# A change to a kernel

A Trainium2 kernel in Tile for eight cores. Each change is traced through the code before it is run; then its result is given, and at the end why.

## The inputs

From the reference program:

~~~python
kernel_name = 'mk_vit_tower_cls_d1_tok_img1024_r4_2f946e'
~~~

The reference program's inputs, by name, type and shape, before any split over the cores:

~~~text
x: bfloat16 [64, 3, 96, 96]
cls_tok: bfloat16 [1, 1, 256]
L0_tok_W: bfloat16 [768, 256]
L0_tok_b: bfloat16 [256]
L0_attn_norm1_w: bfloat16 [256]
L0_attn_norm1_b: bfloat16 [256]
L0_attn_wq: bfloat16 [256, 256]
L0_attn_bq: bfloat16 [256]
L0_attn_wk: bfloat16 [256, 256]
L0_attn_bk: bfloat16 [256]
L0_attn_wv: bfloat16 [256, 256]
L0_attn_bv: bfloat16 [256]
L0_attn_wg: bfloat16 [256, 256]
L0_attn_bg: bfloat16 [256]
L0_attn_wo: bfloat16 [256, 256]
L0_attn_bo: bfloat16 [256]
L0_attn_gn_w: bfloat16 [256]
L0_attn_gn_b: bfloat16 [256]
L0_attn_norm2_w: bfloat16 [256]
L0_attn_norm2_b: bfloat16 [256]
L0_attn_w_in: bfloat16 [256, 1364]
L0_attn_b_in: bfloat16 [1364]
L0_attn_w_out: bfloat16 [682, 256]
L0_attn_b_out: bfloat16 [256]
L0_ffn_gate_w: bfloat16 [64, 256]
L0_ffn_gate_bias: bfloat16 [64]
L0_ffn_eg_w: bfloat16 [64, 128, 256]
L0_ffn_eu_w: bfloat16 [64, 128, 256]
L0_ffn_ed_w: bfloat16 [64, 256, 128]
L0_ffn_sg_w: bfloat16 [256, 256]
L0_ffn_su_w: bfloat16 [256, 256]
L0_ffn_sd_w: bfloat16 [256, 256]
~~~

## The kernel

This version passes the check below.

~~~python
import numpy as np
from concourse import bass, mybir
BF, F16, F32 = mybir.dt.bfloat16, mybir.dt.float16, mybir.dt.float32
ACT = mybir.ActivationFunctionType
ALU = mybir.AluOpType
AX = mybir.AxisListType
EPS = 1e-5
TILES = [(0, 111), (111, 111), (222, 74)]
FCH = [(j * 128, min(128, 682 - j * 128)) for j in range(6)]
T = 296
def input_shard_spec():
    return {"x": (("core_a", "core_b", "hbm"), None, None, None)}
def _consts():
    import ml_dtypes
    ident = np.eye(128, dtype=np.float32)
    gamma = 1.0 - 2.0 ** (-5.0 - np.arange(16))
    tok = np.arange(111)
    img, pos = tok // 37, tok % 37
    diff = pos[None, :] - pos[:, None]
    ok = (img[None, :] == img[:, None]) & (diff >= 0)
    D = np.zeros((128, 4, 2, 2, 111), np.float32)
    for r in range(4):
        for ch in range(2):
            for par in range(2):
                h = ch * 8 + r * 2 + par
                D[:111, r, ch, par, :] = np.where(ok, 0.25 * gamma[h] ** np.maximum(diff, 0), 0.0)
    ind = np.zeros((2, 111), np.float32)
    ind[0, pos == 0] = 1.0
    ind[1, pos != 0] = 1.0
    par = np.zeros((128, 2), np.float32)
    p = np.arange(128)
    par[(p // 16) % 2 == 0, 0] = 1.0
    par[(p // 16) % 2 == 1, 1] = 1.0
    bf = ml_dtypes.bfloat16
    return dict(identb=ident.astype(bf), identh=ident.astype(np.float16), identf=ident,
                D=D.reshape(128, -1).astype(np.float16), ind=ind.astype(bf), par=par)
def kernel(tc, ins, outs):
    nc = tc.nc
    out = outs[0]
    C = {k: nc.inline_tensor(v, name="cst_" + k) for k, v in _consts().items()}
    w = {k.replace("L0_attn_", "").replace("L0_ffn_", "").replace("L0_", ""): v for k, v in ins.items()}
    from contextlib import ExitStack
    with ExitStack() as es:
        cp = es.enter_context(tc.tile_pool(name="const", bufs=1))
        sp = es.enter_context(tc.tile_pool(name="work", bufs=1))
        def load(eng, shape, src, name, dt=BF):
            t = cp.tile(shape, dt, name=name)
            eng.dma_start(out=t[:], in_=src)
            return t
        xs = cp.tile([96, 3, 8, 96], BF, name="xs")
        xv = w["x"].rearrange("b c (g py) w -> c b g (py w)", py=8)
        for c in range(3):
            nc.sync.dma_start(out=xs[:, c].rearrange("p py w -> p (py w)"), in_=xv[c])
        identb = load(nc.scalar, [128, 128], C["identb"][:, :], "identb")
        identh = load(nc.scalar, [128, 128], C["identh"][:, :], "identh", F16)
        identf = load(nc.scalar, [128, 128], C["identf"][:, :], "identf", F32)
        tokw = load(nc.scalar, [128, 6, 256], w["tok_W"].rearrange("(k p) e -> p k e", p=128), "tokw")
        ind = load(nc.scalar, [2, 111], C["ind"][:, :], "ind")
        par = load(nc.scalar, [128, 2], C["par"][:, :], "par", F32)
        clsb = cp.tile([2, 256], BF, name="clsb")
        nc.scalar.dma_start(out=clsb[0:1, :], in_=w["cls_tok"].rearrange("a b e -> (a b) e"))
        nc.scalar.dma_start(out=clsb[1:2, :], in_=w["tok_b"][None, :])
        vecs = cp.tile([32, 128], BF, name="vecs")
        nc.gpsimd.memset(vecs[:], 0.0)
        VI = {}
        row = 0
        for k in ["norm1_w", "norm1_b", "norm2_w", "norm2_b", "bq", "bk", "bg", "gn_w", "gn_b"]:
            nc.gpsimd.dma_start(out=vecs[row:row + 2, :], in_=w[k].rearrange("(a p) -> a p", p=128))
            VI[k] = row
            row += 2
        for k, off in (("bu", 0), ("bgg", 682)):
            nc.gpsimd.dma_start(out=vecs[row:row + 5, :], in_=w["b_in"][off:off + 640].rearrange("(a p) -> a p", p=128))
            nc.gpsimd.dma_start(out=vecs[row + 5:row + 6, 0:42], in_=w["b_in"][off + 640:off + 682][None, :])
            VI[k] = row
            row += 6
        rows = cp.tile([1, 3, 256], BF, name="rows")
        for i, k in enumerate(["bv", "bo", "b_out"]):
            nc.gpsimd.dma_start(out=rows[:, i, :], in_=w[k][None, :])
        W = {}
        for k in ["wq", "wk", "wv", "wg"]:
            W[k] = load(nc.sync, [128, 2, 256], w[k].rearrange("(k p) e -> p k e", p=128), k)
        Dm = load(nc.sync, [128, 4, 444], C["D"][:, :].rearrange("p (r f) -> p r f", r=4), "Dm", F16)
        W["wo"] = load(nc.sync, [128, 2, 256], w["wo"].rearrange("(k p) e -> p k e", p=128), "wo")
        w_in = load(nc.sync, [128, 2, 1364], w["w_in"].rearrange("(k p) e -> p k e", p=128), "w_in")
        w_out = cp.tile([128, 6, 256], BF, name="w_out")
        nc.sync.dma_start(out=w_out[:, 0:5, :], in_=w["w_out"][0:640, :].rearrange("(k p) e -> p k e", p=128))
        nc.sync.dma_start(out=w_out[0:42, 5, :], in_=w["w_out"][640:682, :])
        gw = load(nc.sync, [64, 256], w["gate_w"][:, :], "gw")
        gbias = cp.tile([128, 64], BF, name="gbias")
        nc.sync.dma_start(out=gbias[:], in_=w["gate_bias"][None, :].broadcast_to([128, 64]))
        gb32 = cp.tile([128, 64], F32, name="gb32")
        nc.gpsimd.tensor_scalar(gb32[:], gbias[:], 0.5, None, op0=ALU.add)
        epst = cp.tile([128, 2], F32, name="epst")
        nc.vector.memset(epst[:, 0:1], EPS)
        nc.vector.memset(epst[:, 1:2], EPS * EPS)
        onesr = cp.tile([1, 128], BF, name="onesr")
        nc.gpsimd.memset(onesr[:], 1.0)
        with tc.tile_pool(name="ps1", bufs=2, space=bass.MemoryType.PSUM) as ps, \
                tc.tile_pool(name="psa", bufs=1, space=bass.MemoryType.PSUM) as psa, \
                tc.tile_pool(name="wk", bufs=3) as wk:
            vps = ps.tile([128, 32], BF, tag="tr")
            nc.tensor.transpose(vps[:], vecs[:], identb[0:32, 0:32])
            vec = cp.tile([128, 32], F32, name="vec")
            nc.vector.tensor_copy(vec[:], vps[:])
            V = lambda k, j=0: vec[:, VI[k] + j:VI[k] + j + 1]
            gps = ps.tile([128, 2, 64], BF, tag="tr")
            for ch in range(2):
                nc.tensor.transpose(gps[:, ch, :], gw[:, ch * 128:(ch + 1) * 128], identb[0:64, 0:64])
            gT = cp.tile([128, 2, 64], BF, name="gT")
            nc.vector.tensor_copy(gT[:], gps[:])
            wvc = cp.tile([128, 2, 256], F16, name="wvc")
            mwv = cp.tile([128, 32], F32, name="mwv")
            nc.vector.tensor_reduce(mwv[:], W["wv"][:].rearrange("p k (h d) -> p (k h) d", d=16), AX.X, ALU.add)
            nc.vector.scalar_tensor_tensor(
                wvc[:].rearrange("p k (h d) -> p (k h) d", d=16), mwv[:].unsqueeze(2).broadcast_to([128, 32, 16]), -1.0 / 16,
                W["wv"][:].rearrange("p k (h d) -> p (k h) d", d=16), op0=ALU.mult, op1=ALU.add)
            bvc = cp.tile([1, 256], F16, name="bvc")
            mbv = cp.tile([1, 16], F32, name="mbv")
            bvv = rows[:, 0, :].rearrange("p (h d) -> p h d", d=16)
            nc.vector.tensor_reduce(mbv[:], bvv, AX.X, ALU.add)
            nc.vector.scalar_tensor_tensor(bvc[:].rearrange("p (h d) -> p h d", d=16), mbv[:].unsqueeze(2).broadcast_to([1, 16, 16]),
                                           -1.0 / 16, bvv, op0=ALU.mult, op1=ALU.add)
            pT = sp.tile([128, 6, 8, 37], BF, name="pT")
            nc.gpsimd.memset(pT[:, :, :, 0:1], 0.0)
            xr = sp.tile([96, 3, 6, 8, 16], BF, name="xr")
            for c in range(3):
                src = xs[:, c].rearrange("p py (gw px) -> p gw py px", px=16)
                (nc.vector.tensor_copy, nc.scalar.copy, nc.gpsimd.tensor_copy)[c](xr[:, c], src)
            for c in range(3):
                pp = ps.tile([128, 6, 96], BF, tag="tr")
                for g in range(6):
                    nc.tensor.transpose(pp[:, g, :], xr[:, c, g].rearrange("p py px -> p (py px)"), identb[0:96, 0:96])
                for half in range(2):
                    dst = pT[:, c * 2 + half, :, 1:37].rearrange("p b (gh gw) -> p gw b gh", gw=6)
                    src = pp[:].rearrange("p gw (b gh ph) -> p ph gw b gh", b=8, gh=6)[:, half]
                    (nc.vector.tensor_copy if half else nc.scalar.copy)(dst, src)
            def stats(src, n, tag):
                st = wk.tile([128, 6], F32, tag="st")
                mv = wk.tile([128, 2], F32, tag="mv" + tag)
                rs = wk.tile([128, 1], F32, tag="rs" + tag)
                nc.vector.bn_stats(st[:n], src)
                nc.vector.bn_aggr(mv[:n], st[:n])
                nc.scalar.activation(rs[:n], mv[:n, 1:2], ACT.Sqrt, bias=epst[:n, 0:1])
                nc.vector.reciprocal(rs[:n], rs[:n])
                return mv, rs
            hs, x0, xnT = [], [], sp.tile([128, 2, T], F16, name="xnT")
            def transpose_affine(z, n, t0, dst, kw, kb):
                tp = ps.tile([128, 2, 112], F16, tag="tr")
                for ch in range(2):
                    nc.tensor.transpose(tp[:, ch, :n], z[:n, ch * 128:(ch + 1) * 128], identh[0:n, 0:n])
                if kw is None:
                    nc.vector.tensor_copy(dst[:, :, t0:t0 + n], tp[:, :, :n])
                    return
                nc.scalar.activation(dst[:, 0, t0:t0 + n], tp[:, 0, :n], ACT.Identity, bias=V(kb, 0), scale=V(kw, 0))
                nc.vector.tensor_scalar(dst[:, 1, t0:t0 + n], tp[:, 1, :n], V(kw, 1), V(kb, 1), op0=ALU.mult, op1=ALU.add)
            for i, (t0, n) in enumerate(TILES):
                hp = ps.tile([128, 256], F32, tag="mm")
                pv = pT[:].rearrange("p k b t -> p k (b t)")
                nc.tensor.matmul(hp[:n], ind[:, :n], clsb[:], start=True, stop=False)
                for kc in range(6):
                    nc.tensor.matmul(hp[:n], pv[:, kc, t0:t0 + n], tokw[:, kc, :], start=False, stop=kc == 5)
                mv, rs = stats(hp[:n], n, "a")
                h = sp.tile([128, 256], F32, name=f"h{i}")
                nc.scalar.copy(h[:n], hp[:n])
                xx = sp.tile([128, 256], F32, name=f"x0{i}")
                nc.vector.tensor_scalar(xx[:n], hp[:n], mv[:n, 0:1], rs[:n], op0=ALU.subtract, op1=ALU.mult)
                v2 = wk.tile([128, 1], F32, tag="v2")
                nc.scalar.activation(v2[:n], mv[:n, 1:2], ACT.Sqrt, bias=epst[:n, 1:2], scale=1.0 + EPS)
                nc.vector.reciprocal(v2[:n], v2[:n])
                z = wk.tile([128, 256], F16, tag="z")
                nc.vector.tensor_scalar(z[:n], hp[:n], mv[:n, 0:1], v2[:n], op0=ALU.subtract, op1=ALU.mult)
                hs.append(h)
                x0.append(xx)
                transpose_affine(z, n, t0, xnT, "norm1_w", "norm1_b")
            qT = sp.tile([128, 2, T], F16, name="qT")
            kT = [sp.tile([128, 2, T], F16, name=f"kT{j}") for j in range(2)]
            gate = sp.tile([128, 2, T], F16, name="gate")
            gateb = sp.tile([128, 2, T], F16, name="gateb")
            for ch in range(2):
                m = slice(ch * 128, ch * 128 + 128)
                q = ps.tile([128, T], F32, tag="mm")
                for k in range(2):
                    nc.tensor.matmul(q[:], W["wq"][:, k, m], xnT[:, k, :], start=k == 0, stop=k == 1)
                nc.scalar.activation(qT[:, ch, :], q[:], ACT.Identity, bias=V("bq", ch))
                kk = ps.tile([128, T], F32, tag="mm")
                for k in range(2):
                    nc.tensor.matmul(kk[:], W["wk"][:, k, m], xnT[:, k, :], start=k == 0, stop=k == 1)
                for j in range(2):
                    nc.vector.tensor_scalar(kT[j][:, ch, :], kk[:], V("bk", ch), par[:, j:j + 1], op0=ALU.add, op1=ALU.mult)
            vs = []
            for i, (t0, n) in enumerate(TILES):
                vp = ps.tile([128, 256], F32, tag="mm")
                nc.tensor.matmul(vp[:n], onesr[:, :n], bvc[:], start=True, stop=False)
                for k in range(2):
                    nc.tensor.matmul(vp[:n], xnT[:, k, t0:t0 + n], wvc[:, k, :], start=False, stop=k == 1)
                v = sp.tile([128, 256], F16, name=f"v{i}")
                nc.scalar.copy(v[:n], vp[:n])
                vs.append(v)
            for ch in range(2):
                m = slice(ch * 128, ch * 128 + 128)
                gp = ps.tile([128, T], F32, tag="mm")
                for k in range(2):
                    nc.tensor.matmul(gp[:], W["wg"][:, k, m], xnT[:, k, :], start=k == 0, stop=k == 1)
                nc.scalar.activation(gate[:, ch, :], gp[:], ACT.Silu, bias=V("bg", ch))
                nc.gpsimd.tensor_scalar(gateb[:, ch, :], gate[:, ch, :], V("gn_b", ch), None, op0=ALU.mult)
            x2T = sp.tile([128, 2, T], F16, name="x2T")
            r1 = []
            for i, (t0, n) in enumerate(TILES):
                sT = wk.tile([128, 4, 4, 111], F16, tag="sT")
                for r in range(4):
                    sps = psa.tile([128, 4, 111], F32, tag=f"s{r}")
                    for ch in range(2):
                        for j in range(2):
                            nc.tensor.matmul(sps[:n, ch * 2 + j, :n], kT[j][r * 32:r * 32 + 32, ch, t0:t0 + n],
                                             qT[r * 32:r * 32 + 32, ch, t0:t0 + n], start=True, stop=True)
                    nc.vector.tensor_tensor(sT[:n, r, :, :n], sps[:n, :, :n],
                                            Dm[:n, r, :].rearrange("p (a q) -> p a q", a=4)[:, :, :n], op=ALU.mult)
                rp = ps.tile([128, 256], F32, tag="mm")
                for hd in range(16):
                    ch, r, j = hd // 8, (hd % 8) // 2, hd % 2
                    nc.tensor.matmul(rp[:n, hd * 16:hd * 16 + 16], sT[:n, r, ch * 2 + j, :n], vs[i][:n, hd * 16:hd * 16 + 16],
                                     start=True, stop=True)
                sq = wk.tile([128, 256], F32, tag="sq")
                nc.scalar.activation(sq[:n], rp[:n], ACT.Square, scale=0.25)
                var = wk.tile([128, 16], F32, tag="var")
                nc.vector.tensor_reduce(var[:n], sq[:n].rearrange("p (h d) -> p h d", d=16), AX.X, ALU.add)
                nc.scalar.activation(var[:n], var[:n], ACT.Sqrt, bias=epst[:n, 0:1])
                nc.vector.reciprocal(var[:n], var[:n])
                gn = wk.tile([128, 256], F16, tag="z")
                nc.vector.tensor_tensor(gn[:n].rearrange("p (h d) -> p h d", d=16), rp[:n].rearrange("p (h d) -> p h d", d=16),
                                        var[:n].unsqueeze(2).broadcast_to([n, 16, 16]), op=ALU.mult)
                tp = ps.tile([128, 2, 112], F16, tag="tr")
                mT = wk.tile([128, 2, 111], F16, tag="mT")
                for ch in range(2):
                    nc.tensor.transpose(tp[:, ch, :n], gn[:n, ch * 128:(ch + 1) * 128], identh[0:n, 0:n])
                    nc.vector.scalar_tensor_tensor(mT[:, ch, :n], tp[:, ch, :n], V("gn_w", ch), gate[:, ch, t0:t0 + n],
                                                   op0=ALU.mult, op1=ALU.mult)
                ap_ = ps.tile([128, 256], F32, tag="mm")
                nc.tensor.matmul(ap_[:n], onesr[:, :n], rows[:, 1, :], start=True, stop=False)
                for ch in range(2):
                    nc.tensor.matmul(ap_[:n], gateb[:, ch, t0:t0 + n], W["wo"][:, ch, :], start=False, stop=False)
                for ch in range(2):
                    nc.tensor.matmul(ap_[:n], mT[:, ch, :n], W["wo"][:, ch, :], start=False, stop=ch == 1)
                x1 = wk.tile([128, 256], F32, tag="x1")
                nc.vector.tensor_tensor(x1[:n], ap_[:n], x0[i][:n], op=ALU.add)
                rr = sp.tile([128, 256], F32, name=f"r1{i}")
                nc.gpsimd.tensor_tensor(rr[:n], x1[:n], hs[i][:n], op=ALU.add)
                r1.append(rr)
                mv, rs = stats(x1[:n], n, "b")
                z = wk.tile([128, 256], F16, tag="z")
                nc.vector.tensor_scalar(z[:n], x1[:n], mv[:n, 0:1], rs[:n], op0=ALU.subtract, op1=ALU.mult)
                transpose_affine(z, n, t0, x2T, "norm2_w", "norm2_b")
        h2 = [sp.tile([128, 256], F32, name=f"h2{i}") for i in range(3)]
        xT = sp.tile([128, 2, T], F16, name="xT")
        combT = sp.tile([64, T], F16, name="combT")
        with tc.tile_pool(name="psf", bufs=2, space=bass.MemoryType.PSUM) as pf, \
                tc.tile_pool(name="pso", bufs=1, space=bass.MemoryType.PSUM) as po, \
                tc.tile_pool(name="wf", bufs=3) as wf:
            ops = [po.tile([128, 256], F32, name=f"o{i}") for i in range(3)]
            for i, (t0, n) in enumerate(TILES):
                nc.tensor.matmul(ops[i][:n], onesr[:, :n], rows[:, 2, :], start=True, stop=False)
            for j, (f0, fn) in enumerate(FCH):
                up = pf.tile([128, T], F32, tag="u")
                gp = pf.tile([128, T], F32, tag="g")
                for k in range(2):
                    nc.tensor.matmul(up[:fn], w_in[:, k, f0:f0 + fn], x2T[:, k, :], start=k == 0, stop=k == 1)
                for k in range(2):
                    nc.tensor.matmul(gp[:fn], w_in[:, k, 682 + f0:682 + f0 + fn], x2T[:, k, :], start=k == 0, stop=k == 1)
                s = wf.tile([128, T], F16, tag="s")
                nc.scalar.activation(s[:fn], up[:fn], ACT.Silu, bias=V("bu", j)[:fn])
                f = wf.tile([128, T], F16, tag="f")
                nc.vector.scalar_tensor_tensor(f[:fn], gp[:fn], V("bgg", j)[:fn], s[:fn], op0=ALU.add, op1=ALU.mult)
                for i, (t0, n) in enumerate(TILES):
                    nc.tensor.matmul(ops[i][:n], f[:fn, t0:t0 + n], w_out[:fn, j, :], start=False, stop=j == 5)
            for i, (t0, n) in enumerate(TILES):
                nc.vector.tensor_tensor(h2[i][:n], ops[i][:n], r1[i][:n], op=ALU.add)
                st = wf.tile([128, 6], F32, tag="st")
                mv = wf.tile([128, 2], F32, tag="mv")
                rs = wf.tile([128, 1], F32, tag="rs")
                nc.vector.bn_stats(st[:n], h2[i][:n])
                nc.vector.bn_aggr(mv[:n], st[:n])
                nc.scalar.activation(rs[:n], mv[:n, 1:2], ACT.Sqrt, bias=epst[:n, 0:1])
                nc.vector.reciprocal(rs[:n], rs[:n])
                z = wf.tile([128, 256], F16, tag="z")
                nc.vector.tensor_scalar(z[:n], h2[i][:n], mv[:n, 0:1], rs[:n], op0=ALU.subtract, op1=ALU.mult)
                tp = pf.tile([128, 2, 112], F16, tag="u")
                for ch in range(2):
                    nc.tensor.transpose(tp[:, ch, :n], z[:n, ch * 128:(ch + 1) * 128], identh[0:n, 0:n])
                nc.scalar.copy(xT[:, :, t0:t0 + n], tp[:, :, :n])
                lp = pf.tile([128, 64], F32, tag="g")
                for ch in range(2):
                    nc.tensor.matmul(lp[:n], xT[:, ch, t0:t0 + n], gT[:, ch, :], start=ch == 0, stop=ch == 1)
                sc = wf.tile([128, 64], F32, tag="sc")
                nc.scalar.activation(sc[:n], lp[:n], ACT.Tanh, scale=0.5)
                nc.vector.scalar_tensor_tensor(sc[:n], sc[:n], 0.5, gb32[:n], op0=ALU.mult, op1=ALU.add)
                gs = wf.tile([128, 8], F32, tag="gs")
                nc.vector.tensor_reduce(gs[:n], sc[:n].rearrange("p (g e) -> p g e", e=8), AX.X, ALU.max)
                m8 = wf.tile([128, 8], F32, tag="m8")
                nc.vector.max(m8[:n], gs[:n])
                nc.vector.tensor_scalar(gs[:n], gs[:n], m8[:n, 3:4], None, op0=ALU.is_ge)
                nc.vector.tensor_tensor(sc[:n].rearrange("p (g e) -> p g e", e=8), sc[:n].rearrange("p (g e) -> p g e", e=8),
                                        gs[:n].unsqueeze(2).broadcast_to([n, 8, 8]), op=ALU.mult)
                t8 = wf.tile([128, 8], F32, tag="t8")
                nc.vector.max(t8[:n], sc[:n])
                sm = wf.tile([128, 1], F32, tag="sm")
                nc.vector.tensor_reduce(sm[:n], t8[:n, 0:6], AX.X, ALU.add)
                nc.vector.tensor_scalar(sm[:n], sm[:n], 1e-8, None, op0=ALU.add)
                nc.vector.reciprocal(sm[:n], sm[:n])
                cw = wf.tile([128, 64], F32, tag="cw")
                nc.vector.tensor_scalar(cw[:n], sc[:n], sm[:n], None, op0=ALU.mult)
                comb = wf.tile([128, 64], F16, tag="comb")
                nc.vector.scalar_tensor_tensor(comb[:n], sc[:n], t8[:n, 5:6], cw[:n], op0=ALU.is_ge, op1=ALU.mult)
                ctp = pf.tile([64, 112], F16, tag="g")
                nc.tensor.transpose(ctp[:, :n], comb[:n, :], identh[0:n, 0:n])
                nc.scalar.copy(combT[:, t0:t0 + n], ctp[:, :n])
        fin = sp.tile([128, 3, 256], BF, name="fin")
        nc.gpsimd.memset(fin[:], 0.0)
        combB = sp.tile([128, 64, T], F16, name="combB")
        with tc.tile_pool(name="pb", bufs=4, space=bass.MemoryType.PSUM) as pb:
            for e in range(64):
                cb = pb.tile([128, T], F32, tag="cb")
                nc.tensor.matmul(cb[:], identh[0:64, e:e + 1].broadcast_to([64, 128]), combT[:], start=True, stop=True)
                if e % 2:
                    nc.vector.tensor_copy(combB[:, e, :], cb[:])
                else:
                    nc.scalar.copy(combB[:, e, :], cb[:])
        with tc.tile_pool(name="pm", bufs=2, space=bass.MemoryType.PSUM) as pm, \
                tc.tile_pool(name="py", bufs=1, space=bass.MemoryType.PSUM) as py, \
                tc.tile_pool(name="wm", bufs=3) as wm:
            yp = [py.tile([128, 256], F32, name=f"y{i}") for i in range(3)]
            for e in range(66):
                wn = wm.tile([128, 3, 256], BF, tag="wn")
                if e < 64:
                    nc.sync.dma_start(out=wn[:, 0, :], in_=w["eg_w"][e])
                    nc.sync.dma_start(out=wn[:, 1, :], in_=w["eu_w"][e])
                    nc.sync.dma_start(out=wn[:, 2, :].rearrange("p (k i) -> p k i", k=2), in_=w["ed_w"][e].rearrange("(k p) i -> p k i", p=128))
                else:
                    c = e - 64
                    nc.sync.dma_start(out=wn[:, 0, :], in_=w["sg_w"][c * 128:c * 128 + 128, :])
                    nc.sync.dma_start(out=wn[:, 1, :], in_=w["su_w"][c * 128:c * 128 + 128, :])
                    nc.sync.dma_start(out=wn[:, 2, :].rearrange("p (k i) -> p k i", k=2),
                                      in_=w["sd_w"][:, c * 128:c * 128 + 128].rearrange("(k p) i -> p k i", p=128))
                wp = py.tile([128, 6, 128], BF, tag="wp")
                for b in range(6):
                    nc.tensor.transpose(wp[:, b, :], wn[:].rearrange("p a f -> p (a f)")[:, b * 128:b * 128 + 128], identb[:])
                wt = wm.tile([128, 6, 128], BF, tag="wt")
                nc.vector.tensor_copy(wt[:, 0:3], wp[:, 0:3])
                nc.scalar.copy(wt[:, 3:6], wp[:, 3:6])
                gp = pm.tile([128, T], F32, tag="g")
                up = pm.tile([128, T], F32, tag="u")
                for k in range(2):
                    nc.tensor.matmul(gp[:], wt[:, k, :], xT[:, k, :], start=k == 0, stop=k == 1)
                for k in range(2):
                    nc.tensor.matmul(up[:], wt[:, 2 + k, :], xT[:, k, :], start=k == 0, stop=k == 1)
                s = wm.tile([128, T], F16, tag="s")
                nc.scalar.activation(s[:], gp[:], ACT.Silu)
                mm = wm.tile([128, T], F16, tag="mm")
                if e < 64:
                    uc = wm.tile([128, T], F16, tag="uc")
                    nc.vector.tensor_tensor(uc[:], up[:], combB[:, e, :], op=ALU.mult)
                    nc.vector.tensor_tensor(mm[:], uc[:], s[:], op=ALU.mult)
                else:
                    nc.vector.tensor_tensor(mm[:], up[:], s[:], op=ALU.mult)
                wd = wt[:, 4:6, :].rearrange("p k h -> p (k h)")
                for i, (t0, n) in enumerate(TILES):
                    nc.tensor.matmul(yp[i][:n], mm[:, t0:t0 + n], wd, start=e == 0, stop=e == 65)
            for i, (t0, n) in enumerate(TILES):
                nc.vector.tensor_tensor(fin[:n, i, :], yp[i][:n], h2[i][:n], op=ALU.add)
        every = sp.tile([128, 8, 768], BF, name="every")
        with tc.collective(replica_groups=[list(range(8))], shared_outs=[every[:]], sems=1) as cc:
            (recv,) = cc.sems
            cc.remote_dma_broadcast_einops(every[:], fin[:].rearrange("p t d -> p (t d)"), remote_sem=recv, repeat="R p f -> S p R f")
            cc.wait_inc(recv, 16, acquire=[every[:]])
        ov = out.rearrange("(r i) n d -> (i n) r d", r=8)
        for i, (t0, n) in enumerate(TILES):
            (nc.sync, nc.scalar, nc.gpsimd)[i].dma_start(out=ov[t0:t0 + n], in_=every[:n, :, i * 256:(i + 1) * 256])
~~~

## The check

Each version is built for the chip and then run in the instruction-level simulator with its race detector on. The run must end, and the outputs must be finite and agree with the reference within bounds. A version can fail by a data race, a semaphore race, a deadlock, NaN or inf, wrong values, a read of memory that it has not written, or a refusal by the build. The simulator fills memory that was never written with NaN and refuses most reads of bytes that still belong to an earlier tile. Tile gives a tile its slot at its first write; tiles of one tag take their slots in the order in which the code first writes them, while other ready work may be reordered; a deadlock over slots is found when the kernel is built.

## Change 1, to the kernel above

~~~diff
--- before.py
+++ after.py
@@ -5,11 +5,13 @@
 ALU = mybir.AluOpType
 AX = mybir.AxisListType
 EPS = 1e-5
-TILES = [(0, 111), (111, 111), (222, 74)]
+TILES = [(0, 111), (112, 111), (224, 74)]
 FCH = [(j * 128, min(128, 682 - j * 128)) for j in range(6)]
-T = 296
+T = 298
 def input_shard_spec():
-    return {"x": (("core_a", "core_b", "hbm"), None, None, None)}
+    ax = ("core_a", "core_b", "hbm")
+    return {"x": (ax, None, None, None), "L0_ffn_eg_w": (ax, None, None), "L0_ffn_eu_w": (ax, None, None),
+            "L0_ffn_ed_w": (ax, None, None)}
 def _consts():
     import ml_dtypes
     ident = np.eye(128, dtype=np.float32)
@@ -32,8 +34,11 @@
     par[(p // 16) % 2 == 0, 0] = 1.0
     par[(p // 16) % 2 == 1, 1] = 1.0
     bf = ml_dtypes.bfloat16
-    return dict(identb=ident.astype(bf), identh=ident.astype(np.float16), identf=ident,
-                D=D.reshape(128, -1).astype(np.float16), ind=ind.astype(bf), par=par)
+    e64 = np.arange(64, dtype=np.float32)
+    lists = np.concatenate([(e64[:, None] < e64[None, :]).astype(np.float32), np.ones((64, 64), np.float32), e64[:, None]], 1)
+    iot = np.concatenate([np.tile(e64[None, :], (64, 1)), e64[:, None]], 1)
+    return dict(identb=ident.astype(bf), identh=ident.astype(np.float16),
+                D=D.reshape(128, -1).astype(np.float16), ind=ind.astype(bf), par=par, lists=lists.astype(bf), iot=iot)
 def kernel(tc, ins, outs):
     nc = tc.nc
     out = outs[0]
@@ -53,7 +58,6 @@
             nc.sync.dma_start(out=xs[:, c].rearrange("p py w -> p (py w)"), in_=xv[c])
         identb = load(nc.scalar, [128, 128], C["identb"][:, :], "identb")
         identh = load(nc.scalar, [128, 128], C["identh"][:, :], "identh", F16)
-        identf = load(nc.scalar, [128, 128], C["identf"][:, :], "identf", F32)
         tokw = load(nc.scalar, [128, 6, 256], w["tok_W"].rearrange("(k p) e -> p k e", p=128), "tokw")
         ind = load(nc.scalar, [2, 111], C["ind"][:, :], "ind")
         par = load(nc.scalar, [128, 2], C["par"][:, :], "par", F32)
@@ -88,6 +92,18 @@
         gw = load(nc.sync, [64, 256], w["gate_w"][:, :], "gw")
         gbias = cp.tile([128, 64], BF, name="gbias")
         nc.sync.dma_start(out=gbias[:], in_=w["gate_bias"][None, :].broadcast_to([128, 64]))
+        lists = load(nc.sync, [64, 129], C["lists"][:, :], "lists")
+        iot = load(nc.sync, [64, 65], C["iot"][:, :], "iot", F32)
+        wsn = cp.tile([128, 2, 3, 256], BF, name="wsn")
+        nc.sync.dma_start(out=wsn[:, :, 0, :], in_=w["sg_w"].rearrange("(c p) h -> p c h", p=128))
+        nc.sync.dma_start(out=wsn[:, :, 1, :], in_=w["su_w"].rearrange("(c p) h -> p c h", p=128))
+        for c in range(2):
+            nc.sync.dma_start(out=wsn[:, c, 2, :].rearrange("p (k i) -> p k i", k=2),
+                              in_=w["sd_w"][:, c * 128:c * 128 + 128].rearrange("(p k) i -> p k i", k=2))
+        wen = cp.tile([128, 8, 3, 256], BF, name="wen", tag="big")
+        nc.sync.dma_start(out=wen[:, :, 0, :], in_=w["eg_w"].rearrange("l i h -> i l h"))
+        nc.sync.dma_start(out=wen[:, :, 1, :], in_=w["eu_w"].rearrange("l i h -> i l h"))
+        nc.sync.dma_start(out=wen[:, :, 2, :], in_=w["ed_w"].rearrange("l (p k) i -> p l (k i)", k=2))
         gb32 = cp.tile([128, 64], F32, name="gb32")
         nc.gpsimd.tensor_scalar(gb32[:], gbias[:], 0.5, None, op0=ALU.add)
         epst = cp.tile([128, 2], F32, name="epst")
@@ -95,15 +111,16 @@
         nc.vector.memset(epst[:, 1:2], EPS * EPS)
         onesr = cp.tile([1, 128], BF, name="onesr")
         nc.gpsimd.memset(onesr[:], 1.0)
-        with tc.tile_pool(name="ps1", bufs=2, space=bass.MemoryType.PSUM) as ps, \
-                tc.tile_pool(name="psa", bufs=1, space=bass.MemoryType.PSUM) as psa, \
-                tc.tile_pool(name="wk", bufs=3) as wk:
-            vps = ps.tile([128, 32], BF, tag="tr")
+        with tc.tile_pool(name="psA", bufs=2, space=bass.MemoryType.PSUM) as pab, \
+                tc.tile_pool(name="psS", bufs=1, space=bass.MemoryType.PSUM) as psS, \
+                tc.tile_pool(name="wk", bufs=2) as wk:
+            ps = psa = pf = po = pab
+            vps = ps.tile([128, 32], BF, tag="A", name="pA")
             nc.tensor.transpose(vps[:], vecs[:], identb[0:32, 0:32])
             vec = cp.tile([128, 32], F32, name="vec")
             nc.vector.tensor_copy(vec[:], vps[:])
             V = lambda k, j=0: vec[:, VI[k] + j:VI[k] + j + 1]
-            gps = ps.tile([128, 2, 64], BF, tag="tr")
+            gps = ps.tile([128, 2, 64], BF, tag="A", name="pA")
             for ch in range(2):
                 nc.tensor.transpose(gps[:, ch, :], gw[:, ch * 128:(ch + 1) * 128], identb[0:64, 0:64])
             gT = cp.tile([128, 2, 64], BF, name="gT")
@@ -127,7 +144,7 @@
                 src = xs[:, c].rearrange("p py (gw px) -> p gw py px", px=16)
                 (nc.vector.tensor_copy, nc.scalar.copy, nc.gpsimd.tensor_copy)[c](xr[:, c], src)
             for c in range(3):
-                pp = ps.tile([128, 6, 96], BF, tag="tr")
+                pp = ps.tile([128, 6, 96], BF, tag="A", name="pA")
                 for g in range(6):
                     nc.tensor.transpose(pp[:, g, :], xr[:, c, g].rearrange("p py px -> p (py px)"), identb[0:96, 0:96])
                 for half in range(2):
@@ -143,9 +160,14 @@
                 nc.scalar.activation(rs[:n], mv[:n, 1:2], ACT.Sqrt, bias=epst[:n, 0:1])
                 nc.vector.reciprocal(rs[:n], rs[:n])
                 return mv, rs
-            hs, x0, xnT = [], [], sp.tile([128, 2, T], F16, name="xnT")
+            def padded(name):
+                t = sp.tile([128, 2, T], F16, name=name)
+                nc.gpsimd.memset(t[:, :, 111:112], 0.0)
+                nc.gpsimd.memset(t[:, :, 223:224], 0.0)
+                return t
+            hs, x0, xnT = [], [], padded("xnT")
             def transpose_affine(z, n, t0, dst, kw, kb):
-                tp = ps.tile([128, 2, 112], F16, tag="tr")
+                tp = ps.tile([128, 2, 112], F16, tag="A", name="pA")
                 for ch in range(2):
                     nc.tensor.transpose(tp[:, ch, :n], z[:n, ch * 128:(ch + 1) * 128], identh[0:n, 0:n])
                 if kw is None:
@@ -154,15 +176,15 @@
                 nc.scalar.activation(dst[:, 0, t0:t0 + n], tp[:, 0, :n], ACT.Identity, bias=V(kb, 0), scale=V(kw, 0))
                 nc.vector.tensor_scalar(dst[:, 1, t0:t0 + n], tp[:, 1, :n], V(kw, 1), V(kb, 1), op0=ALU.mult, op1=ALU.add)
             for i, (t0, n) in enumerate(TILES):
-                hp = ps.tile([128, 256], F32, tag="mm")
+                hp = ps.tile([128, 256], F32, tag="B", name="pB")
                 pv = pT[:].rearrange("p k b t -> p k (b t)")
                 nc.tensor.matmul(hp[:n], ind[:, :n], clsb[:], start=True, stop=False)
                 for kc in range(6):
-                    nc.tensor.matmul(hp[:n], pv[:, kc, t0:t0 + n], tokw[:, kc, :], start=False, stop=kc == 5)
+                    nc.tensor.matmul(hp[:n], pv[:, kc, i * 111:i * 111 + n], tokw[:, kc, :], start=False, stop=kc == 5)
                 mv, rs = stats(hp[:n], n, "a")
                 h = sp.tile([128, 256], F32, name=f"h{i}")
                 nc.scalar.copy(h[:n], hp[:n])
-                xx = sp.tile([128, 256], F32, name=f"x0{i}")
+                xx = sp.tile([128, 256], F32, name=f"x0{i}", tag=f"x0{i}")
                 nc.vector.tensor_scalar(xx[:n], hp[:n], mv[:n, 0:1], rs[:n], op0=ALU.subtract, op1=ALU.mult)
                 v2 = wk.tile([128, 1], F32, tag="v2")
                 nc.scalar.activation(v2[:n], mv[:n, 1:2], ACT.Sqrt, bias=epst[:n, 1:2], scale=1.0 + EPS)
@@ -172,24 +194,48 @@
                 hs.append(h)
                 x0.append(xx)
                 transpose_affine(z, n, t0, xnT, "norm1_w", "norm1_b")
+            wsT = sp.tile([128, 2, 6, 128], BF, name="wsT")
+            weT = sp.tile([128, 8, 6, 128], BF, name="weT")
+            wall = sp.tile([128, 8, 8, 768], BF, name="wall")
+            def prep(src, dst, q):
+                wp = psS.tile([128, 6, 128], BF, tag=f"S{q % 4}", name="wp")
+                sv = src.rearrange("p a f -> p (a f)")
+                for b in range(6):
+                    nc.tensor.transpose(wp[:, b, :], sv[:, b * 128:b * 128 + 128], identb[:])
+                e1, e2 = (nc.vector.tensor_copy, nc.scalar.copy) if q % 2 else (nc.scalar.copy, nc.vector.tensor_copy)
+                e1(dst[:, 0:4], wp[:, 0:4])
+                e2(dst[:, 4:6].rearrange("p a f -> p (a f)").rearrange("p (h k) -> p k h", k=2), wp[:, 4:6])
+            def weights_prep():
+                for pc in range(4):
+                    for l in (2 * pc, 2 * pc + 1):
+                        prep(wen[:, l], weT[:, l], l)
+                    dst = wall[:, :, 2 * pc:2 * pc + 2, :].rearrange("p r l f -> p r (l f)")
+                    with tc.collective(replica_groups=[list(range(8))], shared_outs=[dst], sems=1) as cc:
+                        (recv,) = cc.sems
+                        cc.remote_dma_broadcast_einops(dst, weT[:, 2 * pc:2 * pc + 2].rearrange("p l a f -> p (l a f)"),
+                                                       remote_sem=recv, repeat="R p f -> S p R f")
+                        cc.wait_inc(recv, 16, acquire=[dst])
+                for c in range(2):
+                    prep(wsn[:, c], wsT[:, c], c)
+            weights_prep()
             qT = sp.tile([128, 2, T], F16, name="qT")
             kT = [sp.tile([128, 2, T], F16, name=f"kT{j}") for j in range(2)]
             gate = sp.tile([128, 2, T], F16, name="gate")
             gateb = sp.tile([128, 2, T], F16, name="gateb")
             for ch in range(2):
                 m = slice(ch * 128, ch * 128 + 128)
-                q = ps.tile([128, T], F32, tag="mm")
+                q = ps.tile([128, T], F32, tag="B", name="pB")
                 for k in range(2):
                     nc.tensor.matmul(q[:], W["wq"][:, k, m], xnT[:, k, :], start=k == 0, stop=k == 1)
                 nc.scalar.activation(qT[:, ch, :], q[:], ACT.Identity, bias=V("bq", ch))
-                kk = ps.tile([128, T], F32, tag="mm")
+                kk = ps.tile([128, T], F32, tag="B", name="pB")
                 for k in range(2):
                     nc.tensor.matmul(kk[:], W["wk"][:, k, m], xnT[:, k, :], start=k == 0, stop=k == 1)
                 for j in range(2):
                     nc.vector.tensor_scalar(kT[j][:, ch, :], kk[:], V("bk", ch), par[:, j:j + 1], op0=ALU.add, op1=ALU.mult)
             vs = []
             for i, (t0, n) in enumerate(TILES):
-                vp = ps.tile([128, 256], F32, tag="mm")
+                vp = ps.tile([128, 256], F32, tag="B", name="pB")
                 nc.tensor.matmul(vp[:n], onesr[:, :n], bvc[:], start=True, stop=False)
                 for k in range(2):
                     nc.tensor.matmul(vp[:n], xnT[:, k, t0:t0 + n], wvc[:, k, :], start=False, stop=k == 1)
@@ -198,24 +244,24 @@
                 vs.append(v)
             for ch in range(2):
                 m = slice(ch * 128, ch * 128 + 128)
-                gp = ps.tile([128, T], F32, tag="mm")
+                gp = ps.tile([128, T], F32, tag="B", name="pB")
                 for k in range(2):
                     nc.tensor.matmul(gp[:], W["wg"][:, k, m], xnT[:, k, :], start=k == 0, stop=k == 1)
                 nc.scalar.activation(gate[:, ch, :], gp[:], ACT.Silu, bias=V("bg", ch))
                 nc.gpsimd.tensor_scalar(gateb[:, ch, :], gate[:, ch, :], V("gn_b", ch), None, op0=ALU.mult)
-            x2T = sp.tile([128, 2, T], F16, name="x2T")
+            x2T = padded("x2T")
             r1 = []
             for i, (t0, n) in enumerate(TILES):
-                sT = wk.tile([128, 4, 4, 111], F16, tag="sT")
+                sT = wk.tile([128, 4, 4, 111], F16, tag="sT", bufs=2)
                 for r in range(4):
-                    sps = psa.tile([128, 4, 111], F32, tag=f"s{r}")
+                    sps = psS.tile([128, 4, 111], F32, tag=f"S{r}", name="sps")
                     for ch in range(2):
                         for j in range(2):
                             nc.tensor.matmul(sps[:n, ch * 2 + j, :n], kT[j][r * 32:r * 32 + 32, ch, t0:t0 + n],
                                              qT[r * 32:r * 32 + 32, ch, t0:t0 + n], start=True, stop=True)
                     nc.vector.tensor_tensor(sT[:n, r, :, :n], sps[:n, :, :n],
                                             Dm[:n, r, :].rearrange("p (a q) -> p a q", a=4)[:, :, :n], op=ALU.mult)
-                rp = ps.tile([128, 256], F32, tag="mm")
+                rp = ps.tile([128, 256], F32, tag="B", name="pB")
                 for hd in range(16):
                     ch, r, j = hd // 8, (hd % 8) // 2, hd % 2
                     nc.tensor.matmul(rp[:n, hd * 16:hd * 16 + 16], sT[:n, r, ch * 2 + j, :n], vs[i][:n, hd * 16:hd * 16 + 16],
@@ -229,19 +275,19 @@
                 gn = wk.tile([128, 256], F16, tag="z")
                 nc.vector.tensor_tensor(gn[:n].rearrange("p (h d) -> p h d", d=16), rp[:n].rearrange("p (h d) -> p h d", d=16),
                                         var[:n].unsqueeze(2).broadcast_to([n, 16, 16]), op=ALU.mult)
-                tp = ps.tile([128, 2, 112], F16, tag="tr")
+                tp = ps.tile([128, 2, 112], F16, tag="A", name="pA")
                 mT = wk.tile([128, 2, 111], F16, tag="mT")
                 for ch in range(2):
                     nc.tensor.transpose(tp[:, ch, :n], gn[:n, ch * 128:(ch + 1) * 128], identh[0:n, 0:n])
                     nc.vector.scalar_tensor_tensor(mT[:, ch, :n], tp[:, ch, :n], V("gn_w", ch), gate[:, ch, t0:t0 + n],
                                                    op0=ALU.mult, op1=ALU.mult)
-                ap_ = ps.tile([128, 256], F32, tag="mm")
+                ap_ = ps.tile([128, 256], F32, tag="B", name="pB")
                 nc.tensor.matmul(ap_[:n], onesr[:, :n], rows[:, 1, :], start=True, stop=False)
                 for ch in range(2):
                     nc.tensor.matmul(ap_[:n], gateb[:, ch, t0:t0 + n], W["wo"][:, ch, :], start=False, stop=False)
                 for ch in range(2):
                     nc.tensor.matmul(ap_[:n], mT[:, ch, :n], W["wo"][:, ch, :], start=False, stop=ch == 1)
-                x1 = wk.tile([128, 256], F32, tag="x1")
+                x1 = wk.tile([128, 256], F32, tag="sq", name="x1")
                 nc.vector.tensor_tensor(x1[:n], ap_[:n], x0[i][:n], op=ALU.add)
                 rr = sp.tile([128, 256], F32, name=f"r1{i}")
                 nc.gpsimd.tensor_tensor(rr[:n], x1[:n], hs[i][:n], op=ALU.add)
@@ -250,18 +296,19 @@
                 z = wk.tile([128, 256], F16, tag="z")
                 nc.vector.tensor_scalar(z[:n], x1[:n], mv[:n, 0:1], rs[:n], op0=ALU.subtract, op1=ALU.mult)
                 transpose_affine(z, n, t0, x2T, "norm2_w", "norm2_b")
-        h2 = [sp.tile([128, 256], F32, name=f"h2{i}") for i in range(3)]
-        xT = sp.tile([128, 2, T], F16, name="xT")
-        combT = sp.tile([64, T], F16, name="combT")
-        with tc.tile_pool(name="psf", bufs=2, space=bass.MemoryType.PSUM) as pf, \
-                tc.tile_pool(name="pso", bufs=1, space=bass.MemoryType.PSUM) as po, \
-                tc.tile_pool(name="wf", bufs=3) as wf:
-            ops = [po.tile([128, 256], F32, name=f"o{i}") for i in range(3)]
+            h2 = [sp.tile([128, 256], F32, name=f"h2{i}", tag=f"x0{i}") for i in range(3)]
+            xT = padded("xT")
+            comb = sp.tile([128, 3, 64], F16, name="comb")
+            nc.gpsimd.memset(comb[:], 0.0)
+            onec = cp.tile([128, 1], F16, name="onec")
+            nc.gpsimd.memset(onec[:], 1.0)
+            wf = wk
+            ops = [psS.tile([128, 256], F32, tag=f"S{i}", name=f"o{i}") for i in range(3)]
             for i, (t0, n) in enumerate(TILES):
                 nc.tensor.matmul(ops[i][:n], onesr[:, :n], rows[:, 2, :], start=True, stop=False)
             for j, (f0, fn) in enumerate(FCH):
-                up = pf.tile([128, T], F32, tag="u")
-                gp = pf.tile([128, T], F32, tag="g")
+                up = pf.tile([128, T], F32, tag="A", name="pA")
+                gp = pf.tile([128, T], F32, tag="B", name="pB")
                 for k in range(2):
                     nc.tensor.matmul(up[:fn], w_in[:, k, f0:f0 + fn], x2T[:, k, :], start=k == 0, stop=k == 1)
                 for k in range(2):
@@ -283,11 +330,11 @@
                 nc.vector.reciprocal(rs[:n], rs[:n])
                 z = wf.tile([128, 256], F16, tag="z")
                 nc.vector.tensor_scalar(z[:n], h2[i][:n], mv[:n, 0:1], rs[:n], op0=ALU.subtract, op1=ALU.mult)
-                tp = pf.tile([128, 2, 112], F16, tag="u")
+                tp = pf.tile([128, 2, 112], F16, tag="A", name="pA")
                 for ch in range(2):
                     nc.tensor.transpose(tp[:, ch, :n], z[:n, ch * 128:(ch + 1) * 128], identh[0:n, 0:n])
                 nc.scalar.copy(xT[:, :, t0:t0 + n], tp[:, :, :n])
-                lp = pf.tile([128, 64], F32, tag="g")
+                lp = pf.tile([128, 64], F32, tag="B", name="pB")
                 for ch in range(2):
                     nc.tensor.matmul(lp[:n], xT[:, ch, t0:t0 + n], gT[:, ch, :], start=ch == 0, stop=ch == 1)
                 sc = wf.tile([128, 64], F32, tag="sc")
@@ -308,69 +355,84 @@
                 nc.vector.reciprocal(sm[:n], sm[:n])
                 cw = wf.tile([128, 64], F32, tag="cw")
                 nc.vector.tensor_scalar(cw[:n], sc[:n], sm[:n], None, op0=ALU.mult)
-                comb = wf.tile([128, 64], F16, tag="comb")
-                nc.vector.scalar_tensor_tensor(comb[:n], sc[:n], t8[:n, 5:6], cw[:n], op0=ALU.is_ge, op1=ALU.mult)
-                ctp = pf.tile([64, 112], F16, tag="g")
-                nc.tensor.transpose(ctp[:, :n], comb[:n, :], identh[0:n, 0:n])
-                nc.scalar.copy(combT[:, t0:t0 + n], ctp[:, :n])
-        fin = sp.tile([128, 3, 256], BF, name="fin")
-        nc.gpsimd.memset(fin[:], 0.0)
-        combB = sp.tile([128, 64, T], F16, name="combB")
-        with tc.tile_pool(name="pb", bufs=4, space=bass.MemoryType.PSUM) as pb:
-            for e in range(64):
-                cb = pb.tile([128, T], F32, tag="cb")
-                nc.tensor.matmul(cb[:], identh[0:64, e:e + 1].broadcast_to([64, 128]), combT[:], start=True, stop=True)
-                if e % 2:
-                    nc.vector.tensor_copy(combB[:, e, :], cb[:])
-                else:
-                    nc.scalar.copy(combB[:, e, :], cb[:])
-        with tc.tile_pool(name="pm", bufs=2, space=bass.MemoryType.PSUM) as pm, \
-                tc.tile_pool(name="py", bufs=1, space=bass.MemoryType.PSUM) as py, \
-                tc.tile_pool(name="wm", bufs=3) as wm:
-            yp = [py.tile([128, 256], F32, name=f"y{i}") for i in range(3)]
-            for e in range(66):
-                wn = wm.tile([128, 3, 256], BF, tag="wn")
-                if e < 64:
-                    nc.sync.dma_start(out=wn[:, 0, :], in_=w["eg_w"][e])
-                    nc.sync.dma_start(out=wn[:, 1, :], in_=w["eu_w"][e])
-                    nc.sync.dma_start(out=wn[:, 2, :].rearrange("p (k i) -> p k i", k=2), in_=w["ed_w"][e].rearrange("(k p) i -> p k i", p=128))
-                else:
-                    c = e - 64
-                    nc.sync.dma_start(out=wn[:, 0, :], in_=w["sg_w"][c * 128:c * 128 + 128, :])
-                    nc.sync.dma_start(out=wn[:, 1, :], in_=w["su_w"][c * 128:c * 128 + 128, :])
-                    nc.sync.dma_start(out=wn[:, 2, :].rearrange("p (k i) -> p k i", k=2),
-                                      in_=w["sd_w"][:, c * 128:c * 128 + 128].rearrange("(k p) i -> p k i", p=128))
-                wp = py.tile([128, 6, 128], BF, tag="wp")
-                for b in range(6):
-                    nc.tensor.transpose(wp[:, b, :], wn[:].rearrange("p a f -> p (a f)")[:, b * 128:b * 128 + 128], identb[:])
-                wt = wm.tile([128, 6, 128], BF, tag="wt")
-                nc.vector.tensor_copy(wt[:, 0:3], wp[:, 0:3])
-                nc.scalar.copy(wt[:, 3:6], wp[:, 3:6])
-                gp = pm.tile([128, T], F32, tag="g")
-                up = pm.tile([128, T], F32, tag="u")
-                for k in range(2):
-                    nc.tensor.matmul(gp[:], wt[:, k, :], xT[:, k, :], start=k == 0, stop=k == 1)
-                for k in range(2):
-                    nc.tensor.matmul(up[:], wt[:, 2 + k, :], xT[:, k, :], start=k == 0, stop=k == 1)
-                s = wm.tile([128, T], F16, tag="s")
+                nc.vector.scalar_tensor_tensor(comb[:n, i, :], sc[:n], t8[:n, 5:6], cw[:n], op0=ALU.is_ge, op1=ALU.mult)
+            yp = [psS.tile([128, 256], F32, tag=f"S{i}", name=f"y{i}") for i in range(3)]
+            def gu(wg):
+                gp = pab.tile([128, T], F32, tag="A", name="pA")
+                up = pab.tile([128, T], F32, tag="B", name="pB")
+                for k in range(2):
+                    nc.tensor.matmul(gp[:], wg(k), xT[:, k, :], start=k == 0, stop=k == 1)
+                for k in range(2):
+                    nc.tensor.matmul(up[:], wg(2 + k), xT[:, k, :], start=k == 0, stop=k == 1)
+                s = wk.tile([128, T], F16, tag="s", name="s")
                 nc.scalar.activation(s[:], gp[:], ACT.Silu)
-                mm = wm.tile([128, T], F16, tag="mm")
-                if e < 64:
-                    uc = wm.tile([128, T], F16, tag="uc")
-                    nc.vector.tensor_tensor(uc[:], up[:], combB[:, e, :], op=ALU.mult)
-                    nc.vector.tensor_tensor(mm[:], uc[:], s[:], op=ALU.mult)
-                else:
-                    nc.vector.tensor_tensor(mm[:], up[:], s[:], op=ALU.mult)
-                wd = wt[:, 4:6, :].rearrange("p k h -> p (k h)")
+                return s, up
+            def down(m, wd, first=False, last=False):
                 for i, (t0, n) in enumerate(TILES):
-                    nc.tensor.matmul(yp[i][:n], mm[:, t0:t0 + n], wd, start=e == 0, stop=e == 65)
+                    nc.tensor.matmul(yp[i][:n], m[:, t0:t0 + n], wd, start=first, stop=last, skip_group_check=True)
+            cp_ = psS.tile([64, 4], F32, tag="S3", name="cnt")
+            for i, (t0, n) in enumerate(TILES):
+                nc.tensor.matmul(cp_[:, 0:1], comb[:n, i, :], onec[:n], start=i == 0, stop=i == 2)
+            used = sp.tile([64, 1], BF, name="used")
+            usedf = sp.tile([64, 1], F32, name="usedf")
+            nc.vector.tensor_scalar(used[:], cp_[:, 0:1], 0.0, None, op0=ALU.is_gt)
+            nc.vector.tensor_scalar(usedf[:], cp_[:, 0:1], 0.0, None, op0=ALU.is_gt)
+            cq = psS.tile([64, 4], F32, tag="S3", name="cq")
+            nc.tensor.matmul(cq[:, 0:1], lists[:, 0:64], used[:], start=True, stop=True)
+            nc.tensor.matmul(cq[:, 1:2], lists[:, 64:128], used[:], start=True, stop=True)
+            t4 = sp.tile([64, 4], F32, name="t4")
+            nc.vector.tensor_scalar(t4[:, 0:1], cq[:, 0:1], iot[:, 64:65], None, op0=ALU.subtract)
+            nc.vector.tensor_tensor(t4[:, 1:2], cq[:, 1:2], t4[:, 0:1], op=ALU.subtract)
+            nc.vector.tensor_tensor(t4[:, 2:3], cq[:, 0:1], t4[:, 1:2], op=ALU.subtract)
+            nc.vector.scalar_tensor_tensor(t4[:, 3:4], t4[:, 2:3], usedf[:], t4[:, 1:2], op0=ALU.mult, op1=ALU.add)
+            oneh = sp.tile([64, 64], BF, name="oneh")
+            nc.vector.tensor_scalar(oneh[:], iot[:, 0:64], t4[:, 3:4], None, op0=ALU.is_equal)
+            lp_ = psS.tile([1, 64], F32, tag="S3", name="lp_")
+            nc.tensor.matmul(lp_[:], lists[:, 128:129], oneh[:], start=True, stop=True)
+            lst = sp.tile([1, 72], mybir.dt.int32, name="lst")
+            nc.gpsimd.memset(lst[:], 0)
+            nc.vector.tensor_copy(lst[:, 4:68], lp_[:])
+            nc.vector.tensor_scalar(lst[:, 0:1], cq[0:1, 1:2], 0.5, 0.25, op0=ALU.mult, op1=ALU.add)
+            for c in range(2):
+                s, up = gu(lambda b: wsT[:, c, b, :])
+                m = wk.tile([128, T], F16, tag="ms", name="ms")
+                nc.vector.tensor_tensor(m[:], up[:], s[:], op=ALU.mult)
+                down(m, wsT[:, c, 4:6, :].rearrange("p a f -> p (a f)"), first=c == 0)
+            mm = [sp.tile([128, T], F16, name=f"mm{j}") for j in range(2)]
+            for j in range(2):
+                nc.gpsimd.memset(mm[j][:], 0.0)
+            wflat = wall[:].rearrange("p r l f -> p (r l f)")
+            npair = nc.values_load(lst[0:1, 0:1], min_val=0, max_val=32)
+            WB = lambda e, b, nb=1: wflat[:, bass.ds(e * 768 + b * 128, nb * 128)]
+            PE = [mybir.EngineType.PE]
+            with tc.For_i(0, npair, 1, iteration_sync="reg_based") as it:
+                _, ee = nc.values_load_multi_w_load_instructions(lst[0:1, bass.ds(it * 2 + 2, 4)], engines=PE, min_val=0, max_val=63)
+                cb = psS.tile([128, 2, T], F16, tag="S3", name="cb")
+                su = []
+                for j in range(2):
+                    su.append(gu(lambda b: WB(ee[2 + j], b)))
+                    for i, (t0, n) in enumerate(TILES):
+                        n = min(112, T - t0)
+                        nc.tensor.transpose(cb[:, j, t0:t0 + n], comb[:n, i, bass.ds(ee[2 + j], 1)].broadcast_to([n, 128]), identh[0:n, 0:n])
+                for j in range(2):
+                    down(mm[j], WB(ee[j], 4, 2))
+                for j in range(2):
+                    s, up = su[j]
+                    uc = wk.tile([128, T], F16, tag="uc", name="uc")
+                    nc.vector.tensor_tensor(uc[:], s[:], cb[:, j, :], op=ALU.mult)
+                    nc.vector.tensor_tensor(mm[j][:], up[:], uc[:], op=ALU.mult)
+            _, ee = nc.values_load_multi_w_load_instructions(lst[0:1, bass.ds(npair * 2 + 2, 2)], engines=PE, min_val=0, max_val=63)
+            for j in range(2):
+                down(mm[j], WB(ee[j], 4, 2), last=j == 1)
+            fin = sp.tile([128, 3, 256], BF, name="fin")
+            nc.gpsimd.memset(fin[:], 0.0)
             for i, (t0, n) in enumerate(TILES):
                 nc.vector.tensor_tensor(fin[:n, i, :], yp[i][:n], h2[i][:n], op=ALU.add)
-        every = sp.tile([128, 8, 768], BF, name="every")
+        every = cp.tile([128, 8, 768], BF, name="every", tag="big")
         with tc.collective(replica_groups=[list(range(8))], shared_outs=[every[:]], sems=1) as cc:
             (recv,) = cc.sems
             cc.remote_dma_broadcast_einops(every[:], fin[:].rearrange("p t d -> p (t d)"), remote_sem=recv, repeat="R p f -> S p R f")
             cc.wait_inc(recv, 16, acquire=[every[:]])
         ov = out.rearrange("(r i) n d -> (i n) r d", r=8)
         for i, (t0, n) in enumerate(TILES):
-            (nc.sync, nc.scalar, nc.gpsimd)[i].dma_start(out=ov[t0:t0 + n], in_=every[:n, :, i * 256:(i + 1) * 256])
+            (nc.sync, nc.scalar, nc.gpsimd)[i].dma_start(out=ov[i * 111:i * 111 + n], in_=every[:n, :, i * 256:(i + 1) * 256])
~~~

### Trace

1. Hunks in order.
   - `TILES` starts become 0, 112, 224 and T becomes 298. Three expert tensors are sharded on dim 0. `identf` is dropped; `lists` and `iot` are added.
   - New loads are `wsn` and `wen` (tag "big").
   - The PSUM pools become `psA` (tags A, B, bufs 2) and `psS` (S0..S3, bufs 1). `wk` goes to bufs 2.
   - `padded` zeroes columns 111 and 223. `pv` and `ov` use i*111. `h2` shares tag `x0{i}`, and `x1` shares "sq".
   - `prep`/`weights_prep` transpose local experts and broadcast them into `wall` by four collectives.
   - `comb` becomes a [128,3,64] tile. A used-expert list `lst` is built, and a dynamic loop handles two experts per trip with `down` one trip late.
   - `every` takes tag "big".

2. Is every padded column written before it is read? Tiles cover 0..110, 112..222 and 224..297, which leaves 111 and 223. These are the columns memset by `padded` for xnT, x2T and xT. qT, kT, gate, s and f are computed over all T from these, so they are finite. `pT` keeps 296 columns, and `i * 111:i * 111 + n` gives 0, 111, 222. The last slice ends at 296, so it is in range.

3. PSUM banks: A and B take 2+2, S0..S3 take 4, so 8 in all. The largest tiles are [128,298] F32 = 1192 bytes, `sps` = 1776, `wp` = 1536 and `cb` = 2·298·2 = 1192. Each fits one 2 KiB bank.

4. SBUF, per partition, rounded up to 32 bytes.
   - Const: xs 4608, idents 512, tokw 3072, ind/par/clsb/vecs 1024, rows 1536, four W 4096, Dm 3552, wo 1024, w_in 5472, w_out 3072, gw/gbias 640, lists/iot 576, wsn 3072, big 12288, and the small rest 2688. Sum 47232.
   - Work: pT 3552, xr 4608, xnT 1216, h and x0 6144, wsT 3072, weT 12288, wall 98304, qT/kT/gate/gateb 6080, v 1536, x2T 1216, r1 3072, xT 1216, comb 384, list tiles 512, mm 1216, fin 1536. Sum 145952.
   - wk: sT 3552, sq 1024, z 512, mT 448, s/f/ms/uc 2432, sc/cw 512, small tiles 448. Sum 8928, doubled 17856.
   - Total 211040. The Trainium skill's SBUF page gives about 208 KiB usable, so it fits with about 1,800 bytes to spare. Any hidden reservation by the collective is not printed.

5. Is the down-projection layout kept? `wen[p, l, 2, k*128+i]` = ed[2p+k, i]. The transpose gives wp[i, 4+k, p], and the "(h k) -> p k h" view stores it at flat 2h+k. That is row h' = 2h+k in natural order, so `down` sees columns 0..255 as before. `sd_w` uses the same (p k) split. Blocks 0..3 are unchanged.

6. Collectives: source 2·768 = 1536 elements; dst [128, 8, 1536], where l and f merge at stride 768. Expert e = 8r+l lies at e*768 in `wflat`, matching the dim-0 shards. Each collective has its own `recv`, waits 16 and acquires its dst. Can a peer write `every` while this core still reads `wen`? A peer reaches the last send only after acquiring piece 3 from this core, which was sent after l = 6, 7 were transposed out of `wen`. The reuse is therefore ordered by data.

7. Slot order on S3: `cp_`, `cq`, `lp_`, `cb`. The suspicion is that `lst[:, 0:1]` reads `cq` in a line that follows the first write of `lp_`, so could the slot cycle? `lp_` waits for that read. The read needs only `cq` and the memset of `lst`, and columns 0 and 4:68 do not overlap. The read can be scheduled before `tensor_copy(lst[:, 4:68], lp_[:])`, as ready work may be reordered. No cycle follows.

8. List arithmetic. cq0 is the count of used experts below e, and cq1 is the total U. t4_0 = -(unused below e) and t4_1 = U + unused below. For a used e, t4_3 = cq0; for an unused one, t4_1. This is a permutation of 0..63, so `oneh` has one hit per column and `lp_` holds exact integers. Each Vector operation has one PSUM tensor input at most.

9. `npair` = U·0.5+0.25 converted to int32. U = 40 gives 20.25, so 20. U = 41 gives 20.75, which is 21 if the conversion rounds and 20 if it truncates. Truncation would lose one expert. The Trainium skill does not say which rule applies; the 0.25 offset only makes sense with rounding to nearest, so this remains a risk rather than a finding.

10. Loop trips. it=0 loads lst[2:6]: ee[0], ee[1] are 0 from the memset, and ee[2], ee[3] are the first pair. `down(mm[j])` multiplies zeros by finite expert 0 weights. it=10 loads lst[22:26], the previous and current pairs. The last trip at npair=32 loads lst[64:68]. After the loop lst[66:68] gives the last pair, with `last` on the final matmul. All lie inside 72 columns. For odd U the partner is an unused expert whose `comb` column is zero.

11. `cb`: n = 112, 112, 74 fills 298 columns exactly. Row 111 of `comb` is zero by its memset. The PSUM page warns that 2-byte transposes write pairs; offsets 0, 112, 224 and 298+t0 are even, as are the counts, so every pair is an aligned word.

12. Slots in a trip: two A, two B, two s, one cb, two uc. Both `up` tiles are held at once and B has two buffers. All are released in the trip.

13. Accumulation: yp lie in S0..S2, each started once by c=0. No other first matmul touches those banks before `fin`. The read of `mm[j]` by the next trip crosses the back edge; the internals of "reg_based" are not printed, and nothing shown leaves that edge unordered.

14. Forecast. No certain fault was found. The open points are the int32 rounding, the margin of about 1,800 bytes and the loop's synchronisation. The riskiest access is `cb[:, j, :]` over 298 columns, closed by `n = min(112, T - t0)` with `nc.gpsimd.memset(comb[:], 0.0)`. A pass is expected.

Verdict before the run: it passes the check (chance of passing: 77 in 100).

### Result

The version passed the check.

## Why change 1 passed

A near version read memory that it had not written, or went out of bounds:

~~~text
concourse.bass_interp.WorkerFailure: Worker process crashed during simulation: 1 (exit code 1), 2 (exit code 1), 3 (exit code 1), 4 (exit code 1), 5 (exit code 1), 6 (exit code 1), 7 (exit code 1), 8 (exit code 1)
Worker 1 raised RuntimeError: Attempt to read data for sbuf tensor xnT_236 (id: 40) accessed memory that's partially uninitialized
(The other workers' errors are in this exception's `raised`, and on stderr.)
~~~

From that version to this one:

~~~diff
--- before.py
+++ after.py
@@ -166,5 +166,5 @@
                 nc.gpsimd.memset(t[:, :, 223:224], 0.0)
                 return t
-            hs, x0, xnT = [], [], sp.tile([128, 2, T], F16, name="xnT")
+            hs, x0, xnT = [], [], padded("xnT")
             def transpose_affine(z, n, t0, dst, kw, kb):
                 tp = ps.tile([128, 2, 112], F16, tag="A", name="pA")
~~~

The padded layout could most easily have broken. `TILES` now start at 0, 112 and 224 with T = 298, so tile writes cover columns 0 to 110, 112 to 222 and 224 to 297. Columns 111 and 223 receive no tile data, yet the query, key and gate projections read `xnT[:, k, :]` over all 298 columns.

`hs, x0, xnT = [], [], padded("xnT")` keeps this right. `padded` runs `nc.gpsimd.memset(t[:, :, 111:112], 0.0)` and the same for `223:224`, so every column read has a writer.

The near version allocated `xnT` with plain `sp.tile`, the only differing line. Its message names `xnT_236`, "partially uninitialized". The message does not name the reading instruction; likely it is the first matmul over all of T, the one with `W["wq"]`. The rule, that a matmul like this one may not read unwritten bytes, is the check's. The code shows which two columns lack a writer. In the kernel before the change, the starts 0, 111, 222 with T = 296 left no gap.

What a chip would do with those unwritten columns was not run.

The trace in hindsight. The trace closed the real risk: step 2 decided it, finding columns 111 and 223 and the memsets that fill them. The SBUF sum in step 4 recounts to 211040 bytes, about 1,800 below the limit of about 212,800, and the build settles that it fits. The pass also settles step 7's slot order and, in the simulator only, step 13's back edge, whose "reg_based" internals are not printed. Step 9's rounding was a guess: the pass settles it only if some core uses an odd number of experts, since for even counts both rules agree. Step 6 holds although `wait_inc` holds no engine, because `fin` depends on reads of the acquired `wall`.

To carry over. When a change spaces tiles apart with padding columns, list the columns that no tile writes and check that each buffer read over the full width has those columns initialised before that read.
